# A change to a kernel

A Trainium2 kernel in raw Bass. Each change is traced through the code before it is run; then its result is given, and at the end why.

## The inputs

The reference program's inputs, by name, type and shape:

~~~text
L0_attn_data: float32 [2, 512, 512]
L0_attn_weight: float32 [512, 512]
L0_attn_mask: int32 [512, 512]
L0_ffn_w_gate: float32 [1376, 512]
L0_ffn_b_gate: float32 [1376]
L0_ffn_w_up: float32 [1376, 512]
L0_ffn_b_up: float32 [1376]
L0_ffn_w_down: float32 [512, 1376]
L0_ffn_b_down: float32 [512]
L1_attn_Wqkv: float32 [512, 384]
L1_attn_bqkv: float32 [384]
L1_attn_Wo: float32 [128, 512]
L1_attn_bo: float32 [512]
L1_ffn_w_gate: float32 [1376, 512]
L1_ffn_w_up: float32 [1376, 512]
L1_ffn_w_down: float32 [512, 1376]
~~~

## The kernel

This version passes the check below. Parts that the changes do not touch are left out, as marked.

~~~python
from contextlib import ExitStack
import concourse.bass as bass
from concourse import mybir
P = 128
D = 512
KC = D // P
SEQ = 512
TT = SEQ // P
NSTREAM = 2
INTER = 1376
NI = -(-INTER // P)
BLK = 32
EPS = 1e-5
QSCALE = 128.0
ATT_SCALE = 1.0 / float(P) ** 0.5
NPASS = 2 * NSTREAM
ALU = mybir.AluOpType
ACT = mybir.ActivationFunctionType
F32 = mybir.dt.float32
F32R = mybir.dt.float32r
BF16 = mybir.dt.bfloat16
I16 = mybir.dt.int16
I32 = mybir.dt.int32
AX = mybir.AxisListType.X
def build_two_layers(nc, x_in, w_mix, mask, ffn_gu, ffn_d, b_gate, b_up, b_down, w_qkv, b_qk, b_v,
                     w_o, b_o, identity, block_ones, out):
    with ExitStack() as ctx:
        def sb(name, shape, dt=F32):
            return ctx.enter_context(nc.sbuf_tensor(name, shape, dt))
        def sem(name):
            return ctx.enter_context(nc.semaphore(name))
# ... lines 32 to 52 left out
        stage = sb("stage", [P, KC, D])
        maskb = sb("maskb", [P, KC, D], I32)
# ... lines 55 to 60 left out
        qkv = sb("qkv", [P, 3, SEQ])
        qkv_hi = sb("qkv_hi", [P, 3, SEQ], F32R)
        qkv_lo = sb("qkv_lo", [P, 3, SEQ], F32R)
        prob = sb("prob", [P, TT, SEQ])
        out_mag = y
        out_sgn = prob[:].rearrange("p a b -> p (a b)").bitcast(BF16).rearrange("p (t b) -> p t b", t=TT)[:, :, 0:SEQ]
        ident = sb("ident", [P, P])
        ones_blk = sb("ones_blk", [P, P])
        blk_rows = sb("blk_rows", [P, KC * D // BLK])
        keep = sb("keep", [P, KC, D // BLK])
        bg = sb("bg", [P, NI])
        bu = sb("bu", [P, NI])
        bd = sb("bd", [P, D])
        bqk = sb("bqk", [P, 2])
        bv = sb("bv", [P, P])
        bo = sb("bo", [P, D])
        stats = sb("stats", [P, 2, TT, 6])
        mv = sb("mv", [P, 2, TT, 2])
        var_eps = sb("var_eps", [P, 2, TT])
        rstd = sb("rstd", [P, 2, TT])
        neg_mr = sb("neg_mr", [P, TT])
        neg_mr0 = sb("neg_mr0", [P, TT])
        minus_half = sb("minus_half", [P, TT])
        row_max = sb("row_max", [P, TT])
        neg_max = sb("neg_max", [P, TT])
        row_sum = sb("row_sum", [P, TT])
        inv_sum = sb("inv_sum", [P, TT])
        acc = ctx.enter_context(nc.psum_tensor("acc", [P, TT, D], F32))
        ring = ctx.enter_context(nc.psum_tensor("ring", [P, 4, 512], F32))
        x_loaded = [sem(f"x_loaded{t}") for t in range(NSTREAM * TT)]
        mask_loaded, mix_loaded, const_loaded, bias_loaded, attw_loaded = map(
            sem, ["mask_loaded", "mix_loaded", "const_loaded", "bias_loaded", "attw_loaded"])
        gu_loaded = [sem(f"gu_loaded{i}") for i in range(2)]
        d_loaded = [sem(f"d_loaded{i}") for i in range(2)]
        stored = sem("stored")
        in_stats, in_aggr, in_var, in_rstd = map(sem, ["in_stats", "in_aggr", "in_var", "in_rstd"])
        y_ready, transposed, xT_hi_ready, xT_lo_ready = map(
            sem, ["y_ready", "transposed", "xT_hi_ready", "xT_lo_ready"])
        acc_ready, z_ready, mag_ready, sgn_ready, out_mag_ready, out_sgn_ready, out_stats, out_aggr, out_var, out_rstd, out_nmr, u_ready, x_updated = map(
            sem, ["acc_ready", "z_ready", "mag_ready", "sgn_ready", "out_mag_ready", "out_sgn_ready", "out_stats", "out_aggr", "out_var", "out_rstd",
                  "out_nmr", "u_ready", "x_updated"])
        blk_summed, blk_spread, keep_ready, mix_hi_ready = map(
            sem, ["blk_summed", "blk_spread", "keep_ready", "mix_hi_ready"])
        mix_lo_ready = [sem(f"mix_lo_ready{k}") for k in range(KC)]
        masked = [sem(f"masked{k}") for k in range(KC)]
        wgu_hi_ready, wgu_lo_ready, wd_hi_ready, wd_lo_ready = map(
            sem, ["wgu_hi_ready", "wgu_lo_ready", "wd_hi_ready", "wd_lo_ready"])
        gate_ready, up_ready, down_done, silu_done, prod_ready, g_hi_ready, g_ready, trunc_step = map(
            sem, ["gate_ready", "up_ready", "down_done", "silu_done", "prod_ready", "g_hi_ready",
                  "g_ready", "trunc_step"])
        attw_hi_ready, attw_lo_ready = sem("attw_hi_ready"), sem("attw_lo_ready")
        qk_prod, qk_full, qk_hi_ready, qk_lo_ready = map(sem, ["qk_prod", "qk_full", "qk_hi_ready", "qk_lo_ready"])
        v_prod, v_full, v_hi_ready, v_lo_ready = map(sem, ["v_prod", "v_full", "v_hi_ready", "v_lo_ready"])
        scored, maxed, max_scaled, exp_done, sum_inverted, prob_ready = map(
            sem, ["scored", "maxed", "max_scaled", "exp_done", "sum_inverted", "prob_ready"])
        prob_transposed, pT_hi_ready, pT_lo_ready = map(
            sem, ["prob_transposed", "pT_hi_ready", "pT_lo_ready"])
        mixed, oT_hi_ready, oT_lo_ready = map(sem, ["mixed", "oT_hi_ready", "oT_lo_ready"])
        half_set, nmr0_ready, x_updated_last = map(sem, ["half_set", "nmr0_ready", "x_updated_last"])
        def f32(ap):
            return ap.bitcast(F32)
        def pass_bank(p):
            return (2 * NI * p) % 4
        def bank(r):
            return ring[:, r % 4, :]
        def tok(t):
            return slice(t * P, (t + 1) * P)
        def wait_acc_free(eng, n, t):
            if 1 <= n <= 6:
                eng.wait_ge(z_ready, 4 * (n - 1) + t + 1)
            elif n == 7:
                eng.wait_ge(out_sgn_ready, t // 2 + 1)
        def mask_weights(eng, k):
            return eng.tensor_tensor(f32(maskb[:, k]).rearrange("p (b c) -> p b c", c=BLK),
                                     stage[:, k].rearrange("p (b c) -> p b c", c=BLK),
                                     keep[:, k].unsqueeze(2).broadcast_to([P, D // BLK, BLK]), ALU.mult)
        def wait_down(eng, p, i, off=0):
            if i == 1 and p > 0:
                eng.wait_ge(acc_ready, 4 * (p + 1 if p <= NSTREAM else p + 3) + TT)
            elif i >= 2 or p > 0:
                eng.wait_ge(down_done, off + ((NI - 1) * p + max(i - 1, 0)))
        n_out = [1, 2, 5, 6]
        n_in = [3, 4, 7, None]
        block = ctx.enter_context(nc.Block())
        @block.sync
        def _(sp):
            for t in range(TT):
                sp.dma_start(x[:, t], x_in[t]).then_inc(x_loaded[t], 16)
            sp.dma_start(ident[:], identity).then_inc(const_loaded, 16)
            sp.dma_start(ones_blk[:], block_ones).then_inc(const_loaded, 16)
            sp.dma_start(maskb[:], mask).then_inc(mask_loaded, 16)
            sp.dma_start(stage[:], w_mix).then_inc(mix_loaded, 16)
            for t in range(TT, 2 * TT):
                sp.dma_start(x[:, t], x_in[t]).then_inc(x_loaded[t], 16)
            for i in range(2):
                sp.dma_start(raw_gu[:, i], ffn_gu[0, i]).then_inc(gu_loaded[i], 16)
                sp.dma_start(raw_d[:, i], ffn_d[0, i]).then_inc(d_loaded[i], 16)
            for dst, src in ((bg, b_gate), (bu, b_up), (bd, b_down), (bqk, b_qk), (bv, b_v), (bo, b_o)):
                sp.dma_start(dst[:], src).then_inc(bias_loaded, 16)
            for k in range(KC):
                sp.wait_ge(masked[k], 1)
            sp.dma_start(stage[:, 0:3].rearrange("p a b -> p (a b)"), w_qkv).then_inc(attw_loaded, 16)
            sp.dma_start(stage[:, 3], w_o).then_inc(attw_loaded, 16)
            def load_gu(layer, i, g, par):
                sp.wait_ge(wgu_lo_ready, g - 1)
                sp.dma_start(raw_gu[:, par], ffn_gu[layer, i]).then_inc(gu_loaded[par], 16)
            def load_d(layer, i, g, par):
                sp.wait_ge(wd_lo_ready, g - 1)
                sp.dma_start(raw_d[:, par], ffn_d[layer, i]).then_inc(d_loaded[par], 16)
            for p in range(NPASS):
                g0, layer = NI * p, p // NSTREAM
                def load(i):
                    if p > 0 or i >= 2:
                        load_d(layer, i, g0 + i, (g0 + i) % 2)
                    if i + 2 < NI:
                        load_gu(layer, i + 2, g0 + i + 2, (g0 + i) % 2)
                    elif p + 1 < NPASS:
                        load_gu((p + 1) // NSTREAM, i + 2 - NI, g0 + i + 2, (g0 + i) % 2)
                load(0)
                load(1)
                with sp.Fori(0, (NI - 5) // 2) as j:
                    for i in (2, 3):
                        load_d(layer, 2 * j + i, 2 * j + (g0 + i), (g0 + i) % 2)
                        load_gu(layer, 2 * j + (i + 2), 2 * j + (g0 + i + 2), (g0 + i) % 2)
                for i in range(NI - 3, NI):
                    load(i)
            for t in range(NSTREAM * TT):
                if TT <= t < TT + 2:
                    sp.wait_ge(x_updated_last, t - TT + 1)
                else:
                    sp.wait_ge(x_updated, 3 * NSTREAM * TT + t + 1 - (2 if t >= TT else 0))
                sp.dma_start(out[t], x[:, t]).then_inc(stored, 16)
            sp.wait_ge(stored, 16 * NSTREAM * TT)
        @block.gpsimd
        def _(pool):
            G = nc.gpsimd
            G.memset(minus_half[:], -0.5).then_inc(half_set, 1)
            pool.wait_ge(half_set, 1)
            def before(n):
                pool.wait_ge(in_var, n + 1)
                G.tensor_tensor(rstd[:, 0], var_eps[:, 0], minus_half[:], ALU.pow).then_inc(in_rstd, 1)
            def after(n):
                pool.wait_ge(out_var, n + 1)
                G.tensor_tensor(rstd[:, 1], var_eps[:, 1], minus_half[:], ALU.pow).then_inc(out_rstd, 1)
            def split_gu_lo(g, par):
                pool.wait_ge(wgu_hi_ready, g + 1)
                G.tensor_tensor(wgu_lo[:, par].rearrange("p a k m -> p (a k m)"), raw_gu[:, par],
                                f32(wgu_hi[:, par].rearrange("p a k m -> p (a k m)")),
# ... lines 209 to 238 left out
            def attention(s):
                n = 3 + s
                after(n)
                for t in range(TT):
                    pool.wait_ge(u_ready, 4 * n + t + 1)
                    x_t = x[:, 4 * (n % 2) + t]
                    G.tensor_tensor(x_t, x_t, z[:, t], ALU.add).then_inc(x_updated, 1)
                before(n + 2)
            before(0)
            for k in range(KC // 2, KC):
                pool.wait_ge(keep_ready, 1)
                pool.wait_ge(mix_loaded, 16)
                mask_weights(G, k).then_inc(masked[k], 1)
            for k in range(KC // 2, KC):
                pool.wait_ge(mix_hi_ready, k + 1)
                G.tensor_tensor(wide_lo[:, k], f32(maskb[:, k]), f32(wide_hi[:, k]), ALU.subtract).then_inc(mix_lo_ready[k], 1)
            before(1)
            for g in range(2):
# ... lines 257 to 273 left out
        def _(act):
            def split_gu_hi(g, par):
                act.wait_ge(gu_loaded[par], (g // 2 + 1) * 16 if isinstance(g, int) else g * 8 + (16 - 8 * par))
                src = raw_gu[:, par].rearrange("p (a b) -> p a b", a=2)
                nc.scalar.copy(wgu_hi[:, par].rearrange("p a k m -> p a (k m)"), src).then_inc(wgu_hi_ready, 1)
# ... lines 279 to 281 left out
            def xT_hi_tiles(n, r, tiles=range(TT)):
                s = n % 2
                for t in tiles:
                    act.wait_ge(transposed, 4 * n + t + 1)
                    nc.scalar.copy(xT_hi[:, s, :, tok(t)],
                                   bank(r + t).rearrange("p (k m) -> p k m", k=KC)).then_inc(xT_hi_ready, 1)
            def copy_result(n):
                for t in range(TT):
                    act.wait_ge(acc_ready, 4 * n + t + 1)
                    if n >= 1:
                        act.wait_ge(x_updated, 4 * (n - 1) + t + 1)
                    nc.scalar.copy(z[:, t], acc[:, t]).then_inc(z_ready, 1)
            def normalise(n, tiles=range(TT)):
                for t in tiles:
                    act.wait_ge(out_nmr, n + 1 + (t // 2 if n == 7 else 0))
                    nc.scalar.activation(z[:, t], z[:, t], ACT.Identity, bias=neg_mr[:, t:t + 1],
                                         scale=rstd[:, 1, t:t + 1]).then_inc(u_ready, 1)
# ... lines 299 to 358 left out
            def attention(s):
# ... lines 360 to 367 left out
                def exp(t):
                    m = 4 * s + t
                    act.wait_ge(max_scaled, m + 1)
                    if s:
                        act.wait_ge(prob_transposed, m - TT + 1)
                    nc.scalar.activation(prob[:, t], acc[:, t], ACT.Exp, bias=neg_max[:, t:t + 1],
                                         scale=ATT_SCALE, accum_out=row_sum[:, t:t + 1]).then_inc(exp_done, 1)
                def pT_hi(t):
                    act.wait_ge(prob_transposed, 4 * s + t + 1)
                    nc.scalar.copy(wide_hi[:, :, tok(t)],
                                   bank(r + 3 + t).rearrange("p (k m) -> p k m", k=KC)).then_inc(pT_hi_ready, 1)
                def oT_hi(h):
                    act.wait_ge(mixed, 2 * s + h + 1)
                    c = slice(h * SEQ // 2, (h + 1) * SEQ // 2)
                    nc.scalar.copy(qkv_hi[:, 0, c], bank(r + 3)[:, c]).then_inc(oT_hi_ready, 1)
                normalise(3 + s, (0, 1))
                exp(0)
                exp(1)
                exp(2)
                exp(3)
                pT_hi(0)
                act.wait_ge(v_full, s + 1)
                nc.scalar.copy(qkv_hi[:, 2], qkv[:, 2]).then_inc(v_hi_ready, 1)
                pT_hi(1)
                normalise(3 + s, (2, 3))
                pT_hi(2)
                oT_hi(0)
                pT_hi(3)
                oT_hi(1)
                xT_hi_tiles(5 + s, r)
            act.wait_ge(nmr0_ready, 1)
            for t in range(TT):
                nc.scalar.activation(y[:, t], x[:, t], ACT.Identity, bias=neg_mr0[:, t:t + 1],
                                     scale=rstd[:, 0, t:t + 1]).then_inc(y_ready, 1)
            for k in range(KC):
                xT_hi_tiles(0, 0, (k,))
                act.wait_ge(masked[k], 1)
                nc.scalar.copy(wide_hi[:, k], f32(maskb[:, k])).then_inc(mix_hi_ready, 1)
            xT_hi_tiles(1, 0)
            copy_result(0)
            for g in range(2):
                split_gu_hi(g, g)
            normalise(0)
            copy_result(1)
            xT_hi_tiles(2, 0)
            act.wait_ge(bias_loaded, 16 * 6)
            ffn(0)
            ffn(1)
# ... lines 416 to 421 left out
        @block.vector
        def _(dve):
            V = nc.vector
            def stats_before(n):
                s = n % 2
                for t in range(TT):
                    if n < 2:
                        dve.wait_ge(x_loaded[4 * s + t], 16)
                    else:
                        dve.wait_ge(x_updated, 4 * (n - 2) + t + 1)
                    V.bn_stats(stats[:, 0, t], x[:, 4 * s + t]).then_inc(in_stats, 1)
                for t in range(TT):
                    dve.wait_ge(in_stats, 4 * n + t + 1)
                    V.bn_aggr(mv[:, 0, t], stats[:, 0, t]).then_inc(in_aggr, 1)
                dve.wait_ge(in_aggr, 4 * n + TT)
                V.tensor_scalar(var_eps[:, 0], mv[:, 0, :, 1], EPS, None, ALU.add).then_inc(in_var, 1)
            def scale_before(n):
                dve.wait_ge(in_rstd, n + 1)
                for t in range(TT):
                    if n >= 1:
                        dve.wait_ge(transposed, 4 * (n - 1) + t + 1)
                    V.tensor_scalar(y[:, t], x[:, 4 * (n % 2) + t], mv[:, 0, t, 0:1], rstd[:, 0, t:t + 1],
                                    ALU.subtract, ALU.mult).then_inc(y_ready, 1)
            def xT_low(n, r, tiles=range(TT)):
                s = n % 2
                for t in tiles:
                    dve.wait_ge(xT_hi_ready, 4 * n + t + 1)
                    V.tensor_tensor(xT_lo[:, s, :, tok(t)], bank(r + t).rearrange("p (k m) -> p k m", k=KC),
                                    f32(xT_hi[:, s, :, tok(t)]), ALU.subtract).then_inc(xT_lo_ready, 1)
# ... lines 451 to 471 left out
            def result_stats(n, t):
                dve.wait_ge(z_ready, 4 * n + t + 1)
                V.bn_stats(stats[:, 1, t], z[:, t]).then_inc(out_stats, 1)
            def variances(n):
                for t in range(TT):
                    dve.wait_ge(out_stats, 4 * n + t + 1)
                    V.bn_aggr(mv[:, 1, t], stats[:, 1, t]).then_inc(out_aggr, 1)
                dve.wait_ge(out_aggr, 4 * n + TT)
                V.tensor_scalar(var_eps[:, 1], mv[:, 1, :, 1], EPS, None, ALU.add).then_inc(out_var, 1)
            def evacuate(n):
                if n >= 2:
                    for t in range(TT):
                        dve.wait_ge(acc_ready, 4 * n + t + 1)
                        V.tensor_tensor(z[:, t], acc[:, t], (bd if n < 4 else bo)[:], ALU.add).then_inc(z_ready, 1)
                for t in range(TT):
                    result_stats(n, t)
                variances(n)
            def shift_after(n):
                dve.wait_ge(out_rstd, n + 1)
                V.scalar_tensor_tensor(out=neg_mr[:], in0=mv[:, 1, :, 0], scalar=-1.0, in1=rstd[:, 1],
                                       op0=ALU.mult, op1=ALU.mult).then_inc(out_nmr, 1)
# ... lines 493 to 497 left out
            def trunc_count(n, h):
                return 4 * (2 * NI + 2 + h) if n == 7 else 4 * (NI + 2 * h)
            def pass_trunc_count(p, i):
                return 4 * i if p == 2 else 4 * (NI + i + (2 if i >= 1 else 1))
# ... lines 502 to 559 left out
            def attention(s):
                r, c = pass_bank(2), 3 + s
                def softmax_max(t):
                    m = 4 * s + t
                    q = slice(t, t + 1)
                    dve.wait_ge(scored, m + 1)
                    V.reduce_max(row_max[:, q], acc[:, t], AX).then_inc(maxed, 1)
                    dve.wait_ge(maxed, m + 1)
                    V.tensor_scalar(neg_max[:, q], row_max[:, q], -ATT_SCALE, None, ALU.mult).then_inc(max_scaled, 1)
                def softmax_scale(t):
                    m = 4 * s + t
                    q = slice(t, t + 1)
                    dve.wait_ge(exp_done, m + 1)
                    V.reciprocal(inv_sum[:, q], row_sum[:, q]).then_inc(sum_inverted, 1)
                    dve.wait_ge(sum_inverted, m + 1)
                    V.tensor_scalar(prob[:, t], prob[:, t], inv_sum[:, q], None, ALU.mult).then_inc(prob_ready, 1)
                def pT_low(t):
                    dve.wait_ge(pT_hi_ready, 4 * s + t + 1)
                    V.tensor_tensor(wide_lo[:, :, tok(t)], bank(r + 3 + t).rearrange("p (k m) -> p k m", k=KC),
                                    f32(wide_hi[:, :, tok(t)]), ALU.subtract).then_inc(pT_lo_ready, 1)
                def oT_low(h):
                    dve.wait_ge(oT_hi_ready, 2 * s + h + 1)
                    q = slice(h * SEQ // 2, (h + 1) * SEQ // 2)
                    V.tensor_tensor(qkv_lo[:, 0, q], bank(r + 3)[:, q], f32(qkv_hi[:, 0, q]),
                                    ALU.subtract).then_inc(oT_lo_ready, 1)
                evacuate(c)
                for q, a in enumerate((1, 0)):
                    dve.wait_ge(qk_hi_ready, 2 * s + q + 1)
                    V.tensor_tensor(qkv_lo[:, a], qkv[:, a], f32(qkv_hi[:, a]), ALU.subtract).then_inc(qk_lo_ready, 1)
                shift_after(c)
                softmax_max(0)
                softmax_max(1)
                softmax_scale(0)
                softmax_max(2)
                softmax_scale(1)
                softmax_max(3)
                softmax_scale(2)
                dve.wait_ge(v_prod, s + 1)
                V.tensor_tensor(qkv[:, 2].rearrange("p (t d) -> p t d", t=TT),
                                bank(r + 2).rearrange("p (t d) -> p t d", t=TT),
                                bv[:].unsqueeze(1).broadcast_to([P, TT, P]), ALU.add).then_inc(v_full, 1)
                softmax_scale(3)
                pT_low(0)
                dve.wait_ge(v_hi_ready, s + 1)
                V.tensor_tensor(qkv_lo[:, 2], qkv[:, 2], f32(qkv_hi[:, 2]), ALU.subtract).then_inc(v_lo_ready, 1)
                pT_low(1)
                pT_low(2)
                stats_before(c + 2)
                oT_low(0)
                pT_low(3)
                scale_before(c + 2)
                oT_low(1)
                xT_low(c + 2, r)
            stats_before(0)
            dve.wait_ge(in_rstd, 1)
            V.scalar_tensor_tensor(out=neg_mr0[:], in0=mv[:, 0, :, 0], scalar=-1.0, in1=rstd[:, 0],
                                   op0=ALU.mult, op1=ALU.mult).then_inc(nmr0_ready, 1)
            dve.wait_ge(mask_loaded, 16)
            V.reduce_sum(blk_rows[:], maskb[:].rearrange("p k (b c) -> p (k b) c", c=BLK), AX).then_inc(blk_summed, 1)
            dve.wait_ge(blk_spread, 1)
            V.tensor_scalar(keep[:].rearrange("p k b -> p (k b)"), acc[:, 0, 0:KC * D // BLK], 0.0, None,
                            ALU.is_gt).then_inc(keep_ready, 1)
            dve.wait_ge(keep_ready, 1)
            dve.wait_ge(mix_loaded, 16)
            for k in range(KC // 2):
                mask_weights(V, k).then_inc(masked[k], 1)
            xT_low(0, 0, (0,))
            for k in range(KC // 2):
                dve.wait_ge(mix_hi_ready, k + 1)
                V.tensor_tensor(wide_lo[:, k], f32(maskb[:, k]), f32(wide_hi[:, k]), ALU.subtract).then_inc(mix_lo_ready[k], 1)
                xT_low(0, 0, (k + 1,))
            xT_low(0, 0, (3,))
            stats_before(1)
            scale_before(1)
            xT_low(1, 0)
# ... lines 635 to 667 left out
        def _(pe):
            def product(dst, w, m, start, stop):
                terms = [(a, b) for a, b in ((w[0], m[0]), (w[0], m[1]), (w[1], m[0])) if a is not None and b is not None]
                for q, (a, b) in enumerate(terms):
                    ins = nc.tensor.matmul(dst, a, b, start=start and q == 0, stop=stop and q == len(terms) - 1)
                return ins
            def transposes(n, r, free=None):
                for t in range(TT):
                    m = 4 * n + t
                    pe.wait_ge(y_ready, m + 1)
                    if free:
                        free(t)
                    for k in range(KC):
                        ins = nc.tensor.transpose(bank(r + t)[:, tok(k)], y[:, t, tok(k)], ident[:])
                    ins.then_inc(transposed, 1)
            def linear(n, w_hi, w_lo, before_last=None):
                s = n % 2
                for k in range(KC):
                    if n == 0:
                        pe.wait_ge(mix_lo_ready[k], 1)
                    if k == KC - 1 and before_last is not None:
                        before_last()
                    for t in range(TT):
                        if k == 0:
                            pe.wait_ge(xT_lo_ready, 4 * n + t + 1)
                            wait_acc_free(pe, n, t)
                        ins = product(acc[:, t], (xT_hi[:, s, k, tok(t)], xT_lo[:, s, k, tok(t)]),
                                      (w_hi[:, k], w_lo[:, k]), k == 0, k == KC - 1)
                        if k == KC - 1:
                            ins.then_inc(acc_ready, 1)
            def gate_up(s, g, par, b, ring_used=True):
                pe.wait_ge(wgu_lo_ready, g + 1)
                for a, (used, ready) in enumerate(((silu_done, gate_ready), (prod_ready, up_ready))):
                    if ring_used:
# ... lines 702 to 722 left out
                def gu(i, j=0, used=True):
                    gate_up(s, 2 * j + (g0 + i) if not isinstance(j, int) else g0 + i, (g0 + i) % 2, r0 + 2 * i, used)
# ... lines 725 to 737 left out
                    def free(t):
                        g = g0 + NI - 2 + t // 2
                        pe.wait_ge(silu_done if t % 2 == 0 else prod_ready, g + 1)
                    transposes(n_in[p], r0 + 2 * NI, free)
                dn(NI - 1, stop=True)
            def attention(s):
                r, n = pass_bank(2), 4 + s
                def v_tile(t):
                    for k in range(KC):
                        ins = product(bank(r + 2)[:, tok(t)], (xT_hi[:, s, k, tok(t)], xT_lo[:, s, k, tok(t)]),
                                      (wqkv_hi[:, k, tok(2)], wqkv_lo[:, k, tok(2)]), k == 0, k == KC - 1)
                    return ins
                def prob_transpose(t):
                    m = 4 * s + t
                    pe.wait_ge(prob_ready, m + 1)
                    for k in range(KC):
                        ins = nc.tensor.transpose(bank(r + 3 + t)[:, tok(k)], prob[:, t, tok(k)], ident[:])
                    ins.then_inc(prob_transposed, 1)
                def mix(h):
                    q = slice(h * SEQ // 2, (h + 1) * SEQ // 2)
                    pe.wait_ge(pT_lo_ready, 4 * s + 2 * h + 2)
                    for k in range(KC):
                        ins = product(bank(r + 3)[:, q], (qkv_hi[:, 2, tok(k)], qkv_lo[:, 2, tok(k)]),
                                      (wide_hi[:, k, q], wide_lo[:, k, q]), k == 0, k == KC - 1)
                    ins.then_inc(mixed, 1)
                def project(t):
                    pe.wait_ge(oT_lo_ready, 2 * s + t // 2 + 1)
                    product(acc[:, t], (qkv_hi[:, 0, tok(t)], qkv_lo[:, 0, tok(t)]),
                            (wo_hi[:], wo_lo[:]), True, True).then_inc(acc_ready, 1)
                pe.wait_ge(xT_lo_ready, 4 * n + TT)
                pe.wait_ge(attw_lo_ready, 2)
                for q, a in enumerate((1, 0)):
                    for k in range(KC):
                        ins = product(bank(r + q), (wqkv_hi[:, k, tok(a)], wqkv_lo[:, k, tok(a)]),
                                      (xT_hi[:, s, k], xT_lo[:, s, k]), k == 0, k == KC - 1)
                    ins.then_inc(qk_prod, 1)
                v_tile(0)
                v_tile(1)
                pe.wait_ge(qk_lo_ready, 2 * s + 2)
                for t in range(TT):
                    wait_acc_free(pe, n, t)
                    product(acc[:, t], (qkv_hi[:, 0, tok(t)], qkv_lo[:, 0, tok(t)]),
                            (qkv_hi[:, 1], qkv_lo[:, 1]), True, True).then_inc(scored, 1)
                v_tile(2)
                v_tile(3).then_inc(v_prod, 1)
                prob_transpose(0)
                prob_transpose(1)
                prob_transpose(2)
                pe.wait_ge(v_lo_ready, s + 1)
                mix(0)
                prob_transpose(3)
                project(0)
                project(1)
                mix(1)
                def free(t):
                    if t == 3:
                        pe.wait_ge(oT_lo_ready, 2 * s + 2)
                transposes(n + 1, r, free)
                project(2)
                project(3)
            pe.wait_ge(const_loaded, 32)
            transposes(0, 0)
            pe.wait_ge(blk_summed, 1)
            nc.tensor.matmul(acc[:, 0, 0:KC * D // BLK], ones_blk[:], blk_rows[:], start=True, stop=True).then_inc(blk_spread, 1)
            pe.wait_ge(keep_ready, 1)
            linear(0, wide_hi, wide_lo, lambda: transposes(1, 0))
            linear(1, wide_hi, wide_lo)
            pe.wait_ge(xT_lo_ready, 8)
            transposes(2, 0)
            ffn(0)
# ... lines 808 to 812 left out
def kernel(L0_attn_data, L0_attn_weight, L0_attn_mask, L0_ffn_w_gate, L0_ffn_b_gate, L0_ffn_w_up, L0_ffn_b_up,
# ... lines 814 to 818 left out
    def chunked(w):
        return np.asarray(w).reshape(KC, P, -1).transpose(1, 0, 2)
# ... lines 821 to 823 left out
    def by_feature(w):
        return padded(w).reshape(NI, P, KC, P).transpose(0, 3, 2, 1)
    def columns(b):
        return padded(b).reshape(NI, P).T
    def rows(b):
        b = np.asarray(b)
        return np.broadcast_to(b, (P, b.size))
# ... lines 831 to 852 left out
    args = [nc.dram_tensor(k, a.shape, mybir.dt.from_np(a.dtype), kind="ExternalInput").ap()
            for k, a in arrays.items()]
    args.append(nc.dram_tensor("out_dram", (NSTREAM * TT, P, D), F32, kind="ExternalOutput").ap())
# ... lines 856 to 859 left out
~~~

## The check

Each version is built for the chip and then run in the instruction-level simulator with its race detector on. The run must end, and the outputs must be finite and agree with the reference within bounds. A version can fail by a data race, a semaphore race, a deadlock, NaN or inf, wrong values, a read of memory that it has not written, or a refusal by the build. The simulator fills memory that was never written with NaN and refuses most reads of bytes that still belong to an earlier tile.

## Change 1, to the kernel above

~~~diff
--- before.py
+++ after.py
@@ -66,7 +66,7 @@
         out_sgn = prob[:].rearrange("p a b -> p (a b)").bitcast(BF16).rearrange("p (t b) -> p t b", t=TT)[:, :, 0:SEQ]
         ident = sb("ident", [P, P])
         ones_blk = sb("ones_blk", [P, P])
-        blk_rows = sb("blk_rows", [P, KC * D // BLK])
+        blk_rows = sb("blk_rows", [P, KC, D // BLK])
         keep = sb("keep", [P, KC, D // BLK])
         bg = sb("bg", [P, NI])
         bu = sb("bu", [P, NI])
@@ -79,17 +79,19 @@
         var_eps = sb("var_eps", [P, 2, TT])
         rstd = sb("rstd", [P, 2, TT])
         neg_mr = sb("neg_mr", [P, TT])
-        neg_mr0 = sb("neg_mr0", [P, TT])
+        neg_mr0 = sb("neg_mr0", [P, 2])
         minus_half = sb("minus_half", [P, TT])
         row_max = sb("row_max", [P, TT])
         neg_max = sb("neg_max", [P, TT])
         row_sum = sb("row_sum", [P, TT])
-        inv_sum = sb("inv_sum", [P, TT])
+        inv_sum = sb("inv_sum", [P, NSTREAM, TT])
         acc = ctx.enter_context(nc.psum_tensor("acc", [P, TT, D], F32))
         ring = ctx.enter_context(nc.psum_tensor("ring", [P, 4, 512], F32))
         x_loaded = [sem(f"x_loaded{t}") for t in range(NSTREAM * TT)]
-        mask_loaded, mix_loaded, const_loaded, bias_loaded, attw_loaded = map(
-            sem, ["mask_loaded", "mix_loaded", "const_loaded", "bias_loaded", "attw_loaded"])
+        mask_loaded = [sem(f"mask_loaded{k}") for k in range(KC)]
+        mix_loaded = [sem(f"mix_loaded{k}") for k in range(KC)]
+        ident_loaded, ones_loaded, bias_loaded, attw_loaded = map(
+            sem, ["ident_loaded", "ones_loaded", "bias_loaded", "attw_loaded"])
         gu_loaded = [sem(f"gu_loaded{i}") for i in range(2)]
         d_loaded = [sem(f"d_loaded{i}") for i in range(2)]
         stored = sem("stored")
@@ -99,10 +101,9 @@
         acc_ready, z_ready, mag_ready, sgn_ready, out_mag_ready, out_sgn_ready, out_stats, out_aggr, out_var, out_rstd, out_nmr, u_ready, x_updated = map(
             sem, ["acc_ready", "z_ready", "mag_ready", "sgn_ready", "out_mag_ready", "out_sgn_ready", "out_stats", "out_aggr", "out_var", "out_rstd",
                   "out_nmr", "u_ready", "x_updated"])
-        blk_summed, blk_spread, keep_ready, mix_hi_ready = map(
-            sem, ["blk_summed", "blk_spread", "keep_ready", "mix_hi_ready"])
+        blk_summed, blk_spread, keep_ready, masked, mix_hi_ready = map(
+            sem, ["blk_summed", "blk_spread", "keep_ready", "masked", "mix_hi_ready"])
         mix_lo_ready = [sem(f"mix_lo_ready{k}") for k in range(KC)]
-        masked = [sem(f"masked{k}") for k in range(KC)]
         wgu_hi_ready, wgu_lo_ready, wd_hi_ready, wd_lo_ready = map(
             sem, ["wgu_hi_ready", "wgu_lo_ready", "wd_hi_ready", "wd_lo_ready"])
         gate_ready, up_ready, down_done, silu_done, prod_ready, g_hi_ready, g_ready, trunc_step = map(
@@ -111,8 +112,8 @@
         attw_hi_ready, attw_lo_ready = sem("attw_hi_ready"), sem("attw_lo_ready")
         qk_prod, qk_full, qk_hi_ready, qk_lo_ready = map(sem, ["qk_prod", "qk_full", "qk_hi_ready", "qk_lo_ready"])
         v_prod, v_full, v_hi_ready, v_lo_ready = map(sem, ["v_prod", "v_full", "v_hi_ready", "v_lo_ready"])
-        scored, maxed, max_scaled, exp_done, sum_inverted, prob_ready = map(
-            sem, ["scored", "maxed", "max_scaled", "exp_done", "sum_inverted", "prob_ready"])
+        scored, maxed, max_scaled, exp_done, sum_inverted = map(
+            sem, ["scored", "maxed", "max_scaled", "exp_done", "sum_inverted"])
         prob_transposed, pT_hi_ready, pT_lo_ready = map(
             sem, ["prob_transposed", "pT_hi_ready", "pT_lo_ready"])
         mixed, oT_hi_ready, oT_lo_ready = map(sem, ["mixed", "oT_hi_ready", "oT_lo_ready"])
@@ -130,10 +131,6 @@
                 eng.wait_ge(z_ready, 4 * (n - 1) + t + 1)
             elif n == 7:
                 eng.wait_ge(out_sgn_ready, t // 2 + 1)
-        def mask_weights(eng, k):
-            return eng.tensor_tensor(f32(maskb[:, k]).rearrange("p (b c) -> p b c", c=BLK),
-                                     stage[:, k].rearrange("p (b c) -> p b c", c=BLK),
-                                     keep[:, k].unsqueeze(2).broadcast_to([P, D // BLK, BLK]), ALU.mult)
         def wait_down(eng, p, i, off=0):
             if i == 1 and p > 0:
                 eng.wait_ge(acc_ready, 4 * (p + 1 if p <= NSTREAM else p + 3) + TT)
@@ -146,19 +143,24 @@
         def _(sp):
             for t in range(TT):
                 sp.dma_start(x[:, t], x_in[t]).then_inc(x_loaded[t], 16)
-            sp.dma_start(ident[:], identity).then_inc(const_loaded, 16)
-            sp.dma_start(ones_blk[:], block_ones).then_inc(const_loaded, 16)
-            sp.dma_start(maskb[:], mask).then_inc(mask_loaded, 16)
-            sp.dma_start(stage[:], w_mix).then_inc(mix_loaded, 16)
+                if t == 1:
+                    sp.dma_start(ident[:], identity).then_inc(ident_loaded, 16)
+            sp.dma_start(ones_blk[:], block_ones).then_inc(ones_loaded, 16)
+            sp.dma_start(maskb[:, 0], mask[:, 0]).then_inc(mask_loaded[0], 16)
+            sp.dma_start(stage[:, 0], w_mix[:, 0]).then_inc(mix_loaded[0], 16)
+            for k in range(1, KC):
+                sp.dma_start(maskb[:, k], mask[:, k]).then_inc(mask_loaded[k], 16)
+            for k in range(1, KC):
+                sp.dma_start(stage[:, k], w_mix[:, k]).then_inc(mix_loaded[k], 16)
             for t in range(TT, 2 * TT):
                 sp.dma_start(x[:, t], x_in[t]).then_inc(x_loaded[t], 16)
             for i in range(2):
                 sp.dma_start(raw_gu[:, i], ffn_gu[0, i]).then_inc(gu_loaded[i], 16)
+            for i in range(2):
                 sp.dma_start(raw_d[:, i], ffn_d[0, i]).then_inc(d_loaded[i], 16)
             for dst, src in ((bg, b_gate), (bu, b_up), (bd, b_down), (bqk, b_qk), (bv, b_v), (bo, b_o)):
                 sp.dma_start(dst[:], src).then_inc(bias_loaded, 16)
-            for k in range(KC):
-                sp.wait_ge(masked[k], 1)
+            sp.wait_ge(masked, KC)
             sp.dma_start(stage[:, 0:3].rearrange("p a b -> p (a b)"), w_qkv).then_inc(attw_loaded, 16)
             sp.dma_start(stage[:, 3], w_o).then_inc(attw_loaded, 16)
             def load_gu(layer, i, g, par):
@@ -197,7 +199,7 @@
             G.memset(minus_half[:], -0.5).then_inc(half_set, 1)
             pool.wait_ge(half_set, 1)
             def before(n):
-                pool.wait_ge(in_var, n + 1)
+                pool.wait_ge(in_var, n + 2)
                 G.tensor_tensor(rstd[:, 0], var_eps[:, 0], minus_half[:], ALU.pow).then_inc(in_rstd, 1)
             def after(n):
                 pool.wait_ge(out_var, n + 1)
@@ -244,11 +246,16 @@
                     x_t = x[:, 4 * (n % 2) + t]
                     G.tensor_tensor(x_t, x_t, z[:, t], ALU.add).then_inc(x_updated, 1)
                 before(n + 2)
-            before(0)
-            for k in range(KC // 2, KC):
-                pool.wait_ge(keep_ready, 1)
-                pool.wait_ge(mix_loaded, 16)
-                mask_weights(G, k).then_inc(masked[k], 1)
+            for h in range(2):
+                q = slice(2 * h, 2 * h + 2)
+                pool.wait_ge(in_var, h + 1)
+                G.tensor_tensor(rstd[:, 0, q], var_eps[:, 0, q], minus_half[:, q], ALU.pow).then_inc(in_rstd, 1)
+            for k in range(KC):
+                pool.wait_ge(keep_ready, k + 1)
+                pool.wait_ge(mix_loaded[k], 16)
+                G.tensor_tensor(f32(maskb[:, k]).rearrange("p (b c) -> p b c", c=BLK),
+                                stage[:, k].rearrange("p (b c) -> p b c", c=BLK),
+                                keep[:, k].unsqueeze(2).broadcast_to([P, D // BLK, BLK]), ALU.mult).then_inc(masked, 1)
             for k in range(KC // 2, KC):
                 pool.wait_ge(mix_hi_ready, k + 1)
                 G.tensor_tensor(wide_lo[:, k], f32(maskb[:, k]), f32(wide_hi[:, k]), ALU.subtract).then_inc(mix_lo_ready[k], 1)
@@ -380,33 +387,35 @@
                     act.wait_ge(mixed, 2 * s + h + 1)
                     c = slice(h * SEQ // 2, (h + 1) * SEQ // 2)
                     nc.scalar.copy(qkv_hi[:, 0, c], bank(r + 3)[:, c]).then_inc(oT_hi_ready, 1)
+                def v_hi(h):
+                    act.wait_ge(v_full, 2 * s + h + 1)
+                    c = slice(h * SEQ // 2, (h + 1) * SEQ // 2)
+                    nc.scalar.copy(qkv_hi[:, 2, c], qkv[:, 2, c]).then_inc(v_hi_ready, 1)
                 normalise(3 + s, (0, 1))
-                exp(0)
-                exp(1)
-                exp(2)
-                exp(3)
+                v_hi(0)
+                normalise(3 + s, (2, 3))
+                for t in range(TT):
+                    exp(t)
                 pT_hi(0)
-                act.wait_ge(v_full, s + 1)
-                nc.scalar.copy(qkv_hi[:, 2], qkv[:, 2]).then_inc(v_hi_ready, 1)
-                pT_hi(1)
-                normalise(3 + s, (2, 3))
-                pT_hi(2)
+                v_hi(1)
+                for t in range(1, TT):
+                    pT_hi(t)
                 oT_hi(0)
-                pT_hi(3)
                 oT_hi(1)
                 xT_hi_tiles(5 + s, r)
             act.wait_ge(nmr0_ready, 1)
-            for t in range(TT):
+            for t in range(2):
                 nc.scalar.activation(y[:, t], x[:, t], ACT.Identity, bias=neg_mr0[:, t:t + 1],
                                      scale=rstd[:, 0, t:t + 1]).then_inc(y_ready, 1)
             for k in range(KC):
-                xT_hi_tiles(0, 0, (k,))
-                act.wait_ge(masked[k], 1)
+                act.wait_ge(masked, k + 1)
                 nc.scalar.copy(wide_hi[:, k], f32(maskb[:, k])).then_inc(mix_hi_ready, 1)
+                if k < 2:
+                    xT_hi_tiles(0, 0, (2 * k, 2 * k + 1))
+            for g in range(2):
+                split_gu_hi(g, g)
             xT_hi_tiles(1, 0)
             copy_result(0)
-            for g in range(2):
-                split_gu_hi(g, g)
             normalise(0)
             copy_result(1)
             xT_hi_tiles(2, 0)
@@ -422,21 +431,23 @@
         @block.vector
         def _(dve):
             V = nc.vector
-            def stats_before(n):
+            def stats_before(n, tiles=range(TT)):
                 s = n % 2
-                for t in range(TT):
+                for t in tiles:
                     if n < 2:
                         dve.wait_ge(x_loaded[4 * s + t], 16)
                     else:
                         dve.wait_ge(x_updated, 4 * (n - 2) + t + 1)
                     V.bn_stats(stats[:, 0, t], x[:, 4 * s + t]).then_inc(in_stats, 1)
+                if tiles[-1] != TT - 1:
+                    return
                 for t in range(TT):
                     dve.wait_ge(in_stats, 4 * n + t + 1)
                     V.bn_aggr(mv[:, 0, t], stats[:, 0, t]).then_inc(in_aggr, 1)
                 dve.wait_ge(in_aggr, 4 * n + TT)
                 V.tensor_scalar(var_eps[:, 0], mv[:, 0, :, 1], EPS, None, ALU.add).then_inc(in_var, 1)
             def scale_before(n):
-                dve.wait_ge(in_rstd, n + 1)
+                dve.wait_ge(in_rstd, n + 2)
                 for t in range(TT):
                     if n >= 1:
                         dve.wait_ge(transposed, 4 * (n - 1) + t + 1)
@@ -482,7 +493,12 @@
                 if n >= 2:
                     for t in range(TT):
                         dve.wait_ge(acc_ready, 4 * n + t + 1)
-                        V.tensor_tensor(z[:, t], acc[:, t], (bd if n < 4 else bo)[:], ALU.add).then_inc(z_ready, 1)
+                        if n in (4, 5):
+                            dve.wait_ge(sum_inverted, n - 3)
+                            V.scalar_tensor_tensor(out=z[:, t], in0=acc[:, t], scalar=inv_sum[:, n - 4, t:t + 1],
+                                                   in1=bo[:], op0=ALU.mult, op1=ALU.add).then_inc(z_ready, 1)
+                        else:
+                            V.tensor_tensor(z[:, t], acc[:, t], bd[:], ALU.add).then_inc(z_ready, 1)
                 for t in range(TT):
                     result_stats(n, t)
                 variances(n)
@@ -566,13 +582,16 @@
                     V.reduce_max(row_max[:, q], acc[:, t], AX).then_inc(maxed, 1)
                     dve.wait_ge(maxed, m + 1)
                     V.tensor_scalar(neg_max[:, q], row_max[:, q], -ATT_SCALE, None, ALU.mult).then_inc(max_scaled, 1)
-                def softmax_scale(t):
-                    m = 4 * s + t
-                    q = slice(t, t + 1)
-                    dve.wait_ge(exp_done, m + 1)
-                    V.reciprocal(inv_sum[:, q], row_sum[:, q]).then_inc(sum_inverted, 1)
-                    dve.wait_ge(sum_inverted, m + 1)
-                    V.tensor_scalar(prob[:, t], prob[:, t], inv_sum[:, q], None, ALU.mult).then_inc(prob_ready, 1)
+                def v_bias(h):
+                    c, t = slice(h * SEQ // 2, (h + 1) * SEQ // 2), TT // 2
+                    dve.wait_ge(v_prod, 2 * s + h + 1)
+                    V.tensor_tensor(qkv[:, 2, c].rearrange("p (t d) -> p t d", t=t),
+                                    bank(r + 2)[:, c].rearrange("p (t d) -> p t d", t=t),
+                                    bv[:].unsqueeze(1).broadcast_to([P, t, P]), ALU.add).then_inc(v_full, 1)
+                def v_low(h):
+                    c = slice(h * SEQ // 2, (h + 1) * SEQ // 2)
+                    dve.wait_ge(v_hi_ready, 2 * s + h + 1)
+                    V.tensor_tensor(qkv_lo[:, 2, c], qkv[:, 2, c], f32(qkv_hi[:, 2, c]), ALU.subtract).then_inc(v_lo_ready, 1)
                 def pT_low(t):
                     dve.wait_ge(pT_hi_ready, 4 * s + t + 1)
                     V.tensor_tensor(wide_lo[:, :, tok(t)], bank(r + 3 + t).rearrange("p (k m) -> p k m", k=KC),
@@ -582,53 +601,77 @@
                     q = slice(h * SEQ // 2, (h + 1) * SEQ // 2)
                     V.tensor_tensor(qkv_lo[:, 0, q], bank(r + 3)[:, q], f32(qkv_hi[:, 0, q]),
                                     ALU.subtract).then_inc(oT_lo_ready, 1)
-                evacuate(c)
-                for q, a in enumerate((1, 0)):
+                def qk_low(q):
+                    a = 1 - q
                     dve.wait_ge(qk_hi_ready, 2 * s + q + 1)
                     V.tensor_tensor(qkv_lo[:, a], qkv[:, a], f32(qkv_hi[:, a]), ALU.subtract).then_inc(qk_lo_ready, 1)
+                evacuate(c)
+                qk_low(0)
                 shift_after(c)
-                softmax_max(0)
-                softmax_max(1)
-                softmax_scale(0)
-                softmax_max(2)
-                softmax_scale(1)
-                softmax_max(3)
-                softmax_scale(2)
-                dve.wait_ge(v_prod, s + 1)
-                V.tensor_tensor(qkv[:, 2].rearrange("p (t d) -> p t d", t=TT),
-                                bank(r + 2).rearrange("p (t d) -> p t d", t=TT),
-                                bv[:].unsqueeze(1).broadcast_to([P, TT, P]), ALU.add).then_inc(v_full, 1)
-                softmax_scale(3)
+                qk_low(1)
+                v_bias(0)
+                v_low(0)
+                for t in range(TT):
+                    softmax_max(t)
+                stats_before(c + 2, (0, 1))
+                v_bias(1)
                 pT_low(0)
-                dve.wait_ge(v_hi_ready, s + 1)
-                V.tensor_tensor(qkv_lo[:, 2], qkv[:, 2], f32(qkv_hi[:, 2]), ALU.subtract).then_inc(v_lo_ready, 1)
+                v_low(1)
                 pT_low(1)
+                dve.wait_ge(exp_done, 4 * s + TT)
+                V.reciprocal(inv_sum[:, s], row_sum[:]).then_inc(sum_inverted, 1)
                 pT_low(2)
-                stats_before(c + 2)
+                pT_low(3)
+                stats_before(c + 2, (2, 3))
                 oT_low(0)
-                pT_low(3)
                 scale_before(c + 2)
                 oT_low(1)
                 xT_low(c + 2, r)
-            stats_before(0)
-            dve.wait_ge(in_rstd, 1)
-            V.scalar_tensor_tensor(out=neg_mr0[:], in0=mv[:, 0, :, 0], scalar=-1.0, in1=rstd[:, 0],
-                                   op0=ALU.mult, op1=ALU.mult).then_inc(nmr0_ready, 1)
-            dve.wait_ge(mask_loaded, 16)
-            V.reduce_sum(blk_rows[:], maskb[:].rearrange("p k (b c) -> p (k b) c", c=BLK), AX).then_inc(blk_summed, 1)
-            dve.wait_ge(blk_spread, 1)
-            V.tensor_scalar(keep[:].rearrange("p k b -> p (k b)"), acc[:, 0, 0:KC * D // BLK], 0.0, None,
-                            ALU.is_gt).then_inc(keep_ready, 1)
-            dve.wait_ge(keep_ready, 1)
-            dve.wait_ge(mix_loaded, 16)
-            for k in range(KC // 2):
-                mask_weights(V, k).then_inc(masked[k], 1)
-            xT_low(0, 0, (0,))
-            for k in range(KC // 2):
+            def stats_first(h):
+                q = slice(2 * h, 2 * h + 2)
+                for t in (2 * h, 2 * h + 1):
+                    dve.wait_ge(in_stats, t + 1)
+                    V.bn_aggr(mv[:, 0, t], stats[:, 0, t]).then_inc(in_aggr, 1)
+                dve.wait_ge(in_aggr, 2 * h + 2)
+                V.tensor_scalar(var_eps[:, 0, q], mv[:, 0, q, 1], EPS, None, ALU.add).then_inc(in_var, 1)
+            def bn_first(t):
+                dve.wait_ge(x_loaded[t], 16)
+                V.bn_stats(stats[:, 0, t], x[:, t]).then_inc(in_stats, 1)
+            def sum_blocks(k):
+                dve.wait_ge(mask_loaded[k], 16)
+                V.reduce_sum(blk_rows[:, k], maskb[:, k].rearrange("p (b c) -> p b c", c=BLK), AX).then_inc(blk_summed, 1)
+            def keep_blocks(k):
+                dve.wait_ge(blk_spread, k + 1)
+                V.tensor_scalar(keep[:, k], acc[:, k, 0:D // BLK], 0.0, None, ALU.is_gt).then_inc(keep_ready, 1)
+            def mix_low(k):
                 dve.wait_ge(mix_hi_ready, k + 1)
                 V.tensor_tensor(wide_lo[:, k], f32(maskb[:, k]), f32(wide_hi[:, k]), ALU.subtract).then_inc(mix_lo_ready[k], 1)
-                xT_low(0, 0, (k + 1,))
-            xT_low(0, 0, (3,))
+            bn_first(0)
+            bn_first(1)
+            stats_first(0)
+            bn_first(2)
+            dve.wait_ge(in_rstd, 1)
+            V.scalar_tensor_tensor(out=neg_mr0[:], in0=mv[:, 0, 0:2, 0], scalar=-1.0, in1=rstd[:, 0, 0:2],
+                                   op0=ALU.mult, op1=ALU.mult).then_inc(nmr0_ready, 1)
+            bn_first(3)
+            stats_first(1)
+            sum_blocks(0)
+            sum_blocks(1)
+            keep_blocks(0)
+            dve.wait_ge(in_rstd, 2)
+            for t in (2, 3):
+                dve.wait_ge(y_ready, 2)
+                V.tensor_scalar(y[:, t], x[:, t], mv[:, 0, t, 0:1], rstd[:, 0, t:t + 1],
+                                ALU.subtract, ALU.mult).then_inc(y_ready, 1)
+            sum_blocks(2)
+            keep_blocks(1)
+            sum_blocks(3)
+            mix_low(0)
+            keep_blocks(2)
+            keep_blocks(3)
+            xT_low(0, 0, (0, 1))
+            mix_low(1)
+            xT_low(0, 0, (2, 3))
             stats_before(1)
             scale_before(1)
             xT_low(1, 0)
@@ -671,8 +714,8 @@
                 for q, (a, b) in enumerate(terms):
                     ins = nc.tensor.matmul(dst, a, b, start=start and q == 0, stop=stop and q == len(terms) - 1)
                 return ins
-            def transposes(n, r, free=None):
-                for t in range(TT):
+            def transposes(n, r, free=None, tiles=range(TT)):
+                for t in tiles:
                     m = 4 * n + t
                     pe.wait_ge(y_ready, m + 1)
                     if free:
@@ -690,6 +733,8 @@
                     for t in range(TT):
                         if k == 0:
                             pe.wait_ge(xT_lo_ready, 4 * n + t + 1)
+                            if n == 0:
+                                pe.wait_ge(keep_ready, t + 1)
                             wait_acc_free(pe, n, t)
                         ins = product(acc[:, t], (xT_hi[:, s, k, tok(t)], xT_lo[:, s, k, tok(t)]),
                                       (w_hi[:, k], w_lo[:, k]), k == 0, k == KC - 1)
@@ -748,8 +793,7 @@
                                       (wqkv_hi[:, k, tok(2)], wqkv_lo[:, k, tok(2)]), k == 0, k == KC - 1)
                     return ins
                 def prob_transpose(t):
-                    m = 4 * s + t
-                    pe.wait_ge(prob_ready, m + 1)
+                    pe.wait_ge(exp_done, 4 * s + t + 1)
                     for k in range(KC):
                         ins = nc.tensor.transpose(bank(r + 3 + t)[:, tok(k)], prob[:, t, tok(k)], ident[:])
                     ins.then_inc(prob_transposed, 1)
@@ -772,34 +816,42 @@
                                       (xT_hi[:, s, k], xT_lo[:, s, k]), k == 0, k == KC - 1)
                     ins.then_inc(qk_prod, 1)
                 v_tile(0)
-                v_tile(1)
+                v_tile(1).then_inc(v_prod, 1)
                 pe.wait_ge(qk_lo_ready, 2 * s + 2)
                 for t in range(TT):
                     wait_acc_free(pe, n, t)
                     product(acc[:, t], (qkv_hi[:, 0, tok(t)], qkv_lo[:, 0, tok(t)]),
                             (qkv_hi[:, 1], qkv_lo[:, 1]), True, True).then_inc(scored, 1)
+                pe.wait_ge(v_full, 2 * s + 1)
                 v_tile(2)
                 v_tile(3).then_inc(v_prod, 1)
                 prob_transpose(0)
                 prob_transpose(1)
                 prob_transpose(2)
-                pe.wait_ge(v_lo_ready, s + 1)
+                pe.wait_ge(v_full, 2 * s + 2)
+                prob_transpose(3)
+                pe.wait_ge(v_lo_ready, 2 * s + 2)
                 mix(0)
-                prob_transpose(3)
+                mix(1)
                 project(0)
                 project(1)
-                mix(1)
                 def free(t):
                     if t == 3:
                         pe.wait_ge(oT_lo_ready, 2 * s + 2)
                 transposes(n + 1, r, free)
                 project(2)
                 project(3)
-            pe.wait_ge(const_loaded, 32)
-            transposes(0, 0)
-            pe.wait_ge(blk_summed, 1)
-            nc.tensor.matmul(acc[:, 0, 0:KC * D // BLK], ones_blk[:], blk_rows[:], start=True, stop=True).then_inc(blk_spread, 1)
-            pe.wait_ge(keep_ready, 1)
+            def spread_blocks(k):
+                pe.wait_ge(blk_summed, k + 1)
+                nc.tensor.matmul(acc[:, k, 0:D // BLK], ones_blk[:], blk_rows[:, k], start=True, stop=True).then_inc(blk_spread, 1)
+            pe.wait_ge(ident_loaded, 16)
+            transposes(0, 0, tiles=(0, 1))
+            pe.wait_ge(ones_loaded, 16)
+            spread_blocks(0)
+            spread_blocks(1)
+            transposes(0, 0, tiles=(2, 3))
+            spread_blocks(2)
+            spread_blocks(3)
             linear(0, wide_hi, wide_lo, lambda: transposes(1, 0))
             linear(1, wide_hi, wide_lo)
             pe.wait_ge(xT_lo_ready, 8)
~~~

### Trace

1. Hunks in order.
- `blk_rows` becomes [P, 4, 16]; `neg_mr0` [P, 2]; `inv_sum` [P, 2, 4].
- `mask_loaded` and `mix_loaded` split per k; `const_loaded` splits into `ident_loaded` and `ones_loaded`; `masked` becomes one counter; `prob_ready` and `mask_weights` go.
- SP: per-k loads, `sp.wait_ge(masked, KC)`.
- Pool: `before` waits on `in_var` n+2; the first `rstd` comes in halves; all four maskings run here.
- ACT: `v_hi(h)`, reordered attention, only y tiles 0 and 1.
- DVE: `stats_before` tiles, `in_rstd` n+2, deferred softmax scaling in `evacuate`, `v_bias`, `v_low`, new prologue.
- PE: `keep_ready` wait in `linear`, `prob_transpose` on `exp_done`, two `v_prod` increments, `spread_blocks(k)` into `acc[:, k]`.

2. Counts. `stats_first` raises `in_var` to 1 and 2, and `stats_before(n)` raises it to n+2, matching `before(n)`. `in_rstd` follows the same numbers, matching `scale_before`. `in_stats` and `in_aggr` reach 4 after the prologue, so 4n+t+1 holds. `v_prod`, `v_full`, `v_hi_ready` and `v_lo_ready` rise twice per stream, matching 2s+h+1. Any other waits on these counters in the omitted lines are not printed.

3. Can `y_ready` be met by the wrong engine? ACT supplies 1 and 2. DVE runs `dve.wait_ge(y_ready, 2)` before supplying 3 and 4. The increments are ordered.

4. Prologue progress. PE runs transposes 0 and 1, spreads 0 and 1, transposes 2 and 3, spreads 2 and 3. `keep_blocks(0)` needs spread 0, which needs `sum_blocks(0)` and ACT's y tiles, both earlier. `mix_low(0)` needs `masked` 1, hence `keep_ready` 1. `xT_low(0, 0, (2, 3))` needs ACT past k=1, hence `masked` 2. No cycle forms.

5. Prologue memory. `spread_blocks(k)` writes bank k of `acc`; `keep_blocks(k)` reads it after `blk_spread` k+1; `linear(0)` overwrites it after `pe.wait_ge(keep_ready, t + 1)`. Pool overwrites `maskb[:, k]` after `keep_ready` k+1, which follows `sum_blocks(k)` through the spread. `masked` has Pool as its only source, and the overwrite of `stage` waits for 4. Tile halves of `rstd`, `var_eps` and `mv` are disjoint, and `neg_mr0` reads columns 0:2 after `in_rstd` 1.

6. Does `before(1)` overwrite `rstd[:, 0]` under ACT's first reads? It waits on `in_var` 3, raised after `xT_low(0, 0, (0, 1))`, which follows the transposes of ACT's y tiles. That chain covers it.

7. Banks in attention. NI = 11 and `pass_bank(2)` = 44 % 4 = 0, so r = 0. K and Q sit in ring banks 0 and 1, V in bank 2, `prob_transpose(t)` in banks 3, 0, 1, 2, and `mix` in bank 3.

8. V in bank 2. `v_bias(0)` reads columns 0:256 after `v_prod` 2s+1; `v_tile(2)` waits on `v_full` 2s+1. `v_bias(1)` reads after `v_prod` 2s+2, and `prob_transpose(3)` waits on `v_full` 2s+2 before overwriting. Between those, PE writes banks 3, 0, 1. The Trainium skill, page "PSUM — Partial Sum Buffer", states that a first matmul clears written-bits of the bank and leaves data, so the finished tiles survive later `start=True` groups.

9. Mix in bank 3. `mix(0)` waits on `pT_lo_ready` 4s+2, which covers `pT_hi(0)` and `pT_low(0)`, the last readers of the transposed tile there. It writes `bank(3)[:, 0:256]` and raises `mixed` to 2s+1.

10. Who touches bank 3 next? In the passing order `project(0)` stood between `mix(0)` and `mix(1)`, and its line `pe.wait_ge(oT_lo_ready, 2 * s + t // 2 + 1)` held PE until `oT_low(0)` finished, which itself follows `oT_hi(0)`. Now `mix(1)` follows `mix(0)` directly. Its only wait is `pe.wait_ge(pT_lo_ready, 4 * s + 2 * h + 2)`, value 4 for s=0, raised by `pT_low(3)`.

11. Is `mix(1)` ordered with `oT_hi(0)`? ACT runs `act.wait_ge(mixed, 2 * s + h + 1)`, value 1, then reads `bank(r + 3)[:, 0:256]`. `mix(1)` writes `bank(3)[:, 256:512]` with twelve matmuls. `pT_low(3)` precedes `oT_low(0)` on DVE and depends only on `pT_hi(3)`, which precedes `oT_hi(0)` on ACT. So `mix(1)` learns nothing about `oT_hi(0)`. In the other direction ACT waits only for `mix(0)`. `oT_low(0)`, waiting on `oT_hi_ready` 1, is likewise unordered with `mix(1)`.

12. Do disjoint columns save it? The same PSUM page of the Trainium skill states that two engines on one bank and quadrant collide even at disjoint columns, giving an error status and wrong reads. All three accesses span 128 partitions. ACT's read is released when `mix(0)` completes and `pT_hi(3)` is done; `mix(1)` is released one DVE instruction after `pT_hi(3)`. The two are live together, and no line orders them: a bank conflict at s=0, repeated at s=1.

13. The `acc` overwrite. `project(0)` writes `acc[:, 0]` after `oT_lo_ready`, whose chain runs through `mix`, `pT_low`, `prob_transpose` and `exp_done`; `project(0)` follows `mix(1)`, so all four exps are covered. `softmax_max` reads precede each exp through `max_scaled`.

14. Deferred scaling. `row_sum` is read after `exp_done` 4s+4. `sum_inverted` reaches s+1, and `evacuate(4)` waits for 1, `evacuate(5)` for 2; the call for n=5 is not printed. The partition of `acc[:, t]` after `project(t)` is the query token, as in `inv_sum[:, s, t]`, and scaling before adding `bo` is algebraically the same. `bv` is added before mixing, so it is scaled consistently. One tensor input is in PSUM, which is legal. For n=6 the branch now adds `bd`; whether `evacuate(6)` is called lies in omitted lines. Stream 1's `exp` overwrites `row_sum` after `max_scaled` 5, which DVE raises behind the reciprocal, with `evacuate(4)` waiting on `sum_inverted` before it.

15. Attention progress. `stats_before(c + 2, (0, 1))` needs `x_updated` 4c+2, from Pool after `normalise(3 + s, (0, 1))`, first on ACT. `v_hi(0)` needs `v_bias(0)`, which needs `v_tile(1)`, issued before the `qk_lo_ready` wait. `v_hi(1)` follows `pT_hi(0)`; `v_bias(1)`, behind `stats_before(c + 2, (0, 1))` on DVE, itself waits only for `v_tile(3)`. `normalise` of tiles 2 and 3, behind `v_hi(0)` on ACT, itself waits on `out_nmr` only. Every wait has an earlier source.

16. Weighing. Counts, prologue and values close on printed lines. The one fault found is the ACT and DVE reads of ring bank 3 unordered against `mix(1)`, structural on every schedule because the wait in `project(0)` no longer sits between them. The run is expected to stop at the first attention stream with a PSUM bank conflict, reported as a data race.

Verdict before the run: it fails with a data race (chance of passing: 14 in 100).

### Result

The version failed with a data race.

~~~text
PsumBankConflict: PSUM bank conflict (core 0): Activation READ(ring) and the earlier PE WRITE(ring) both use PSUM bank 7, partitions 0-31, and nothing orders them: the earlier instruction is PE instruction #1096 and engine Activation is only synchronized with PE instructions through #1084.
Prior Instruction I-3188 :  PE Matmult out=[dt.float32@ring_set+1792:[[2048, 128], [1, 256]]] in=[dt.float32r@wide_hi_set+1792:[[2048, 128], [1, 256]], dt.float32r@qkv_lo_set+1408:[[1536, 128], [1, 128]]] start_tensor_calc=False stop_tensor_calc=True tile_size=(128, 128) tile_position=(0, 0)  update:S[mixed]++1
Current Instruction I-954 : ACT TensorCopy wait:S[mixed]>=1 out=[dt.float32r@qkv_hi_set:[[1536, 128], [1, 256]]] in=[dt.float32@ring_set+1536:[[2048, 128], [1, 256]]]  update:S[oT_hi_ready]++1
~~~

## Trying a fix

Steps 10 to 12 found it: `ring+1792` is `mix(1)`, #1096, twelve matmuls past #1084, `mix(0)`, which `mixed>=1` covers; ACT's `ring+1536` read is `oT_hi(0)`. `mix(1)` must follow `oT_low(0)`; placing it behind `project(0)` restores that, ordering `oT_low(0)` before `oT_hi(1)` too.

~~~diff
--- before.py
+++ after.py
@@ -833,7 +833,7 @@
                 pe.wait_ge(v_lo_ready, 2 * s + 2)
                 mix(0)
-                mix(1)
                 project(0)
                 project(1)
+                mix(1)
                 def free(t):
                     if t == 3:
~~~

`project(0)` holds PE on `oT_lo_ready` 2s+1, so both first-half reads of bank 3 end before `mix(1)` writes it. No cycle follows: `oT_low(0)` needs only `mix(0)`, `oT_hi(0)` and earlier x updates, none behind `mix(1)`. No count changes. `prob_transpose(3)` stays ahead of `mix(0)`, guarded by `v_full`. The remaining risk is a later fault in the deferred scaling or in left-out lines that the first stop hid. Chance of passing: 88 in 100.

The patched version passed the check.

The run confirms that the simulator finds no conflict once `mix(1)` follows `project(0)`; the patched version was not run on a chip. The patch cures the fault and gives up the direct succession of the two mixes, while the rest of the change stays. In the forecast, "needs only `mix(0)`, `oT_hi(0)` and earlier x updates" is false: `oT_low(0)` also stands behind `pT_low(3)` on DVE, which needs `prob_transpose(3)`. That call precedes `mix(0)`, so no cycle forms.

## Why change 1 failed

The deciding rule is in the Trainium skill, page "PSUM — Partial Sum Buffer": two engines on one bank and quadrant must be ordered, even at disjoint columns. Before the change, the `oT_lo_ready` wait in `project(0)`, placed between the mixes, kept the second half's writes behind both reads of the first.

By that page, an overlap on a chip ends in status 1004 with wrong reads (not run).

The trace in hindsight. Steps 10 to 12 decided it, and they hold: the lost wait, the unordered pair and the rule on disjoint columns. The second unordered reader of step 11, `oT_low(0)`, is not named by the message; the patched version orders it before `mix(1)` by the wait in `project(0)`.

Step 13 leaned on `project(0)` following `mix(1)`. In the patched version it no longer does, but `prob_transpose(3)` before `mix(0)` still covers all four exps.

Steps 2 and 14 left doubts about waits and `evacuate` calls in left-out lines, and "first on ACT" in step 15 holds for the printed lines of `attention` only. The patched version keeps those counts and that order, so the doubts are settled for the simulator.

To carry over. When PE calls are reordered in raw Bass, list the waits carried by each call that moved, and check that each matmul group is still ordered with the ACT and DVE reads and writes of the same PSUM bank and quadrant, including those of other columns.
